# A change to a kernel

A Trainium2 kernel in raw Bass. Each change is traced through the code before it is run; then its result is given, and at the end why.

## The inputs

From the reference program:

~~~python
kernel_name = 'mk_gnn_preln_d4_gnn_r8_69f7ee'
~~~

The reference program's inputs, by name, type and shape:

~~~text
x: float32 [12500, 64]
src: int32 [200000]
dst: int32 [200000]
edge_attr_16: float32 [200000, 16]
edge_type_8: int32 [200000]
edge_weight: float32 [200000]
edge_weight1: float32 [200000, 1]
node_type_4: int32 [12500]
L0_gnn_Wk: float32 [4, 64, 64]
L0_gnn_Wq: float32 [4, 64, 64]
L0_gnn_Wv: float32 [4, 64, 64]
L0_gnn_Wa: float32 [4, 64, 64]
L0_gnn_rel_att: float32 [4, 8, 16, 16]
L0_gnn_rel_msg: float32 [4, 8, 16, 16]
L0_gnn_rel_pri: float32 [4, 8]
L1_gnn_Wa: float32 [64, 64]
L1_gnn_att_w: float32 [128, 1]
L1_gnn_Wg: float32 [64, 64]
L1_gnn_gate_w: float32 [192, 1]
L2_gnn_coeff: float32 [64, 4]
L3_gnn_W1: float32 [144, 64]
L3_gnn_b1: float32 [64]
L3_gnn_W2: float32 [144, 64]
L3_gnn_b2: float32 [64]
L3_gnn_W3: float32 [144, 64]
L3_gnn_b3: float32 [64]
~~~

## The kernel

This version passes the check below. Parts that the changes do not touch are left out, as marked.

~~~python
from contextlib import ExitStack
import numpy as np
import concourse.bass as bass
from concourse import mybir
ALU = mybir.AluOpType
ACT = mybir.ActivationFunctionType
AX = mybir.AxisListType.X
F32 = mybir.dt.float32
BF16 = mybir.dt.bfloat16
F16 = mybir.dt.float16
I32 = mybir.dt.int32
U32 = mybir.dt.uint32
P = 128
N = 12500
E = 200000
D = 64
H = 4
# ... lines 18 to 21 left out
T = -(-N // P)
NP = T * P
REST = N - (P - 1) * T
assert 0 < REST < T
# ... lines 26 to 30 left out
assert NC * C == J
EP = P * J
LAST = E - (P - 1) * J
assert NC % 2 == 0 and 0 < LAST < J and T % 2 == 0
# ... lines 35 to 38 left out
assert T % GRP == 0
GROUPS = T // GRP
LNG = 8
LNGS = -(-T // LNG)
HOT = GROUPS * P // 2
# ... lines 44 to 46 left out
RING = 28
STEP = 4
SHARE = 5
assert STAT <= P and J % STEP == 0 and RING % STEP == 0
EVEN = 112
BIG = 1e30
EPS = 1e-5
ROUND = float(3 * 2 ** 22)
R0 = D + 2 * H
R1 = D + 3 + D
# ... lines 57 to 66 stand in the diff
JP = SEGS * SEG
PART = 1569
PARTS = 8
assert PART * PARTS > P * T and 2 * (SEGS + 1) <= 512
def wait(eng, sem, value):
    if isinstance(value, int) and value <= 0:
        return
    eng.wait_ge(sem, value)
    if not isinstance(value, int) and eng is CARRIER.get("sync"):
        eng.sem_inc(CARRIER["passed"], 1)
# ... lines 77 to 84 left out
def sl(i, scale, offset, size):
    start = i * scale + offset
    return slice(start, start + size) if isinstance(start, int) else bass.ds(start, size)
# ... lines 88 to 91 left out
def alloc(nc, ctx):
    g = Gnn()
    def sb(name, shape, dt=F32):
        return ctx.enter_context(nc.sbuf_tensor(name, shape, dt))
# ... lines 96 to 104 left out
    g.first = sb("first", [P, 1], I32)
# ... lines 106 to 110 left out
    g.ident = sb("ident", [P, P])
# ... lines 112 to 115 left out
    g.Wkv = sb("Wkv", [P, 2, P])
# ... lines 117 to 124 left out
    g.Wt = sb("Wt", [P, 3, D])
# ... lines 126 to 129 left out
    def new_pool_sem(name):
        made.append(ctx.enter_context(nc.semaphore(f"pool{len(made)}_{name}")))
# ... lines 132 to 147 left out
def new_sem(nc, ctx, name):
    handle = ctx.enter_context(nc.semaphore(name))
    LAYER.append(handle)
    return handle
def pool_sem(g, name):
    return g.new_pool_sem(name)
# ... lines 154 to 161 left out
def view(g, at, *shape, dt=F32):
    n = int(np.prod(shape))
    if dt in (BF16, F16):
        ap = g.arena[:, at:at + -(-n // 2)].bitcast(dt)[:, 0:n]
        end = at + -(-n // 2)
    else:
        ap = g.arena[:, at:at + n]
        end = at + n
        if dt != F32:
            ap = ap.bitcast(dt)
    assert end <= ARENA, end
    if len(shape) == 2:
        ap = ap.rearrange("p (a b) -> p a b", b=shape[1])
    if len(shape) == 3:
        ap = ap.rearrange("p (a b c) -> p a b c", b=shape[1], c=shape[2])
    return ap, end
def kept_dst(g):
    return view(g, ARENA - JP, JP, dt=I32)[0]
def rows_of(flat, first, last):
    return flat[first * J:last * J].rearrange("(p j) -> p j", j=J)
NORM_OPS = 8
def norm_buffers(g, at):
    xs, at = view(g, at, GRP, D)
    mean, at = view(g, at, GRP)
    var, at = view(g, at, GRP)
    return (xs, mean, var), at
def norm_cols(nc, dve, g, i, bufs, s_n, s_root):
    v = nc.vector
    xs, mean, var = bufs
    cols, full = sl(i, GRP, 0, GRP), [P, GRP, D]
    done = lambda n: dve.wait_ge(s_n, i * NORM_OPS + n)
    v.tensor_scalar(xs, g.X[:, cols, :], 1.0 / D, None, ALU.mult).then_inc(s_n, 1)
    done(1)
    v.tensor_reduce(mean, xs, AX, ALU.add).then_inc(s_n, 1)
    done(2)
    v.tensor_tensor(g.H[:, cols, :], g.X[:, cols, :], mean.unsqueeze(2).to_broadcast(full), ALU.subtract)\
     .then_inc(s_n, 1)
    done(3)
    v.tensor_tensor(xs, g.H[:, cols, :], g.H[:, cols, :], ALU.mult).then_inc(s_n, 1)
    done(4)
    v.tensor_reduce(var, xs, AX, ALU.add).then_inc(s_n, 1)
    done(5)
# ... lines 204 to 206 left out
    done(7)
# ... lines 208 to 212 left out
def first_phase(nc, ctx, g, a):
    sem = lambda n: new_sem(nc, ctx, "fp_" + n)
    s_pad, s_din, s_xin, s_ein, s_w, s_wlate, s_wconv, s_zero = map(sem, (
# ... lines 216 to 220 left out
    s_n, s_root, s_hm, s_tr, s_ht, s_kv, s_kvc, s_q, s_tab, s_tca, s_qdone = map(sem, (
        "norm", "root", "masked", "turned", "turned_copied", "kv", "kv_copied", "q_copied", "tab", "tab_copied", "q_stored"))
    s_start, s_look, s_d, s_one = map(sem, ("starts", "ends_stored", "d", "types"))
    s_win = pool_sem(g, "windows")
    s_lkd = pool_sem(g, "looked")
    s_scat = pool_sem(g, "scattered")
# ... lines 227 to 229 left out
    assert GROUP % 2 == 0 and 0 < TAIL <= GROUP
# ... lines 231 to 238 left out
    assert AHEAD + FILLED * GROUP == BLANKS and FILLED < MIDDLE + 2
    S1 = SEGS + 1
    at = 0
    q, at = view(g, at, T, D)
    sq = q
    hm, at = view(g, at, GROUP, NT * D)
    ht, kv, tb = ([None] * 2 for _ in range(3))
    for b in range(2):
        ht[b], at = view(g, at, 2 * P)
        kv[b], at = view(g, at, P)
        tb[b], at = view(g, at, ET, 2 * D)
    zeros, at = view(g, at, J)
    prev, at = view(g, at, 1, dt=I32)
    ty, at = view(g, at, T, dt=I32)
    tyf, at = view(g, at, T)
    att, at = view(g, at, ET, D)
    attT, at = view(g, at, ET, D)
    pri, at = view(g, at, ET)
    waT, at = view(g, at, 2 * D)
    vecs, at = view(g, at, 8)
    a2cols, at = view(g, at, P)
    steps_at = at
    steps, at = view(g, at, PART * PARTS, dt=BF16)
    iota_i, at = view(g, at, PART, dt=I32)
    iota_h, at = view(g, at, PART, dt=F16)
# ... lines 264 to 266 left out
    begin_i, at = view(g, at, PARTS, dt=I32)
    begin, at = view(g, at, PARTS)
    heads, at = view(g, at, 1)
    limits, at = view(g, at, PARTS)
    bits, at = view(g, at, SEGS, dt=I32)
    samp, at = view(g, at, 2, S1, dt=BF16)
    delta, at = view(g, at, 2, S1, dt=BF16)
    dm, at = view(g, at, P)
    dm_b, at = view(g, at, P, dt=BF16)
    node_i, at = view(g, at, T1, dt=I32)
    node, at = view(g, at, T1)
    row, at = view(g, at, T1)
    inner_seg, at = view(g, at, T1)
    seg_i, at = view(g, at, T1, dt=I32)
    position, at = view(g, at, T1)
    part_i, at = view(g, at, 1, dt=I32)
    part, at = view(g, at, 1)
    look, at = view(g, at, 1, dt=I32)
    f, at = view(g, at, 8)
    dst_all = kept_dst(g)
    dst = dst_all[:, 0:J]
    assert at <= ARENA - JP, at
    window, over = view(g, steps_at, T1, SEG, dt=I32)
    window_l, over = view(g, over, T1, SEG, dt=BF16)
    assert over <= steps_at + PART * PARTS // 2
    src, idx8 = g.src[:, :], g.spread[:, :].bitcast(I32)
    mean, var, rstd, ends, start, has = (g.small[:, k, :] for k in (0, 1, 2, 3, 6, 7))
# ... lines 294 to 296 left out
    last = slice(P - 1, P)
    with ExitStack() as inner:
        bank = lambda n: inner.enter_context(nc.psum_tensor("fp_" + n, [P, 512], F32))
        ps_t = bank("turn")
        ps_k = [bank(f"kv{b}") for b in range(2)]
        ps_b = [[bank(f"tab{b}{k}") for k in range(2)] for b in range(2)]
        ps_s = bank("samples")
# ... lines 304 to 308 left out
        def _(sp):
            def load(out, in_, signal, slow=False):
                sp.dma_start(out, in_, allow_slow_non_contiguous=slow).then_inc(signal, 16)
            def edges_in(buf, flat, signal):
                load(buf[0:EVEN, :], rows_of(flat, 0, EVEN), signal)
                load(buf[EVEN:P - 1, :], rows_of(flat, EVEN, P - 1), signal)
                load(buf[last, 0:LAST], flat[(P - 1) * J:E].rearrange("(a j) -> a j", a=1), signal)
# ... lines 316 to 318 left out
            for p0, p1 in ((0, EVEN), (EVEN, P - 1)):
                load(g.X[p0:p1, :, :], a["x"][p0 * T:p1 * T, :].rearrange("(p t) f -> p t f", t=T), s_xin)
                load(ty[p0:p1, :], a["node_type_4"][p0 * T:p1 * T].rearrange("(p t) -> p t", t=T), s_xin)
            load(g.X[last, 0:REST, :], a["x"][(P - 1) * T:N, :].rearrange("(a t) f -> a t f", a=1), s_xin)
            load(ty[last, 0:REST], a["node_type_4"][(P - 1) * T:N].rearrange("(a t) -> a t", a=1), s_xin)
# ... lines 324 to 326 left out
            load(prev[1:P, :], a["dst"][0:(P - 1) * J].rearrange("(p j) -> p j", j=J)[:, J - 1:J], s_ein, slow=True)
# ... lines 328 to 337 left out
            for n in range(AHEAD):
                blank(slice(n, n + 1))
# ... lines 340 to 349 left out
            with sp.Fori(1, FILLED) as i:
                body(i, GROUP, filling=True)
            with sp.Fori(FILLED, MIDDLE + 2) as i:
                body(i, GROUP)
            for k in range(3):
# ... lines 355 to 360 stand in the diff
            wait(sp, s_start, 2)
            sp.dma_start(g.end_tab.rearrange("(p t) a -> p (t a)", t=T), g.end_i[:, :]).then_inc(s_look, 16)
            with sp.Fori(MIDDLE + 2, PAIRS - 1) as i:
# ... lines 364 to 370 stand in the diff
        @block.gpsimd
        def _(pool):
            pool.memset(g.ident[:, :], 0.0).then_inc(s_const, 1)
            pool.iota(iota_i, pattern=[[1, PART]], base=0, channel_multiplier=0).then_inc(s_const, 1)
            pool.iota(begin_i, pattern=[[PART, PARTS]], base=0, channel_multiplier=0).then_inc(s_const, 1)
# ... lines 376 to 378 left out
            pool.affine_select(out=g.ident[:, :], in_=g.ident[:, :], compare_op=ALU.not_equal, fill=1.0,
                               base=0, pattern=[[-1, P]], channel_multiplier=1).then_inc(s_const, 1)
            pool.wait_ge(s_const, 6)
            pool.affine_select(out=dm, in_=g.ident[:, :], compare_op=ALU.not_equal, fill=-1.0,
# ... lines 383 to 391 left out
            for t in range(T):
                if t == GROUP * (MIDDLE + 2):
                    pool.wait_ge(s_look, 16)
                    pool.indirect_dma_start(out=look, out_offset=None, in_=g.end_tab,
                                            in_offset=bass.IndirectOffsetOnAxis(ap=g.first[:, 0:1].bitcast(U32), axis=0))\
# ... lines 397 to 402 left out
        def _(act):
            def load(out, in_, signal=s_w, slow=False):
                act.dma_start(out, in_, allow_slow_non_contiguous=slow).then_inc(signal, 16)
            for k in range(NT):
                r = slice(k % 2 * D, k % 2 * D + D)
                load(g.Wkv[r, k // 2, 0:D], a["L0_gnn_Wk"][k])
                load(g.Wkv[r, k // 2, D:P], a["L0_gnn_Wv"][k])
                load(g.Wq[r, k // 2, :], a["L0_gnn_Wq"][k])
            act.wait_ge(s_pad, 2)
            for h in range(H):
                r = slice(h * HS, h * HS + HS)
                load(att[r, :, h * HS:h * HS + HS], a["L0_gnn_rel_att"][h].rearrange("t d o -> d t o"))
                load(g.Wrel[D + h * HS:D + h * HS + HS, :, D + h * HS:D + h * HS + HS],
                     a["L0_gnn_rel_msg"][h].rearrange("t d o -> d t o"))
                load(pri[r, :], a["L0_gnn_rel_pri"][h:h + 1, :].to_broadcast([HS, ET]))
            for k in range(NT):
                for half in (slice(0, D), slice(D, P)):
                    load(g.Wout[half, k * D:k * D + D], a["L0_gnn_Wa"][k], s_wlate)
            gw = a["L1_gnn_gate_w"]
            for r in (slice(0, D), slice(D, P)):
                load(g.W1[r, 0:D], a["L1_gnn_Wa"], s_wlate)
                load(g.W1[r, D:2 * D], a["L1_gnn_Wg"], s_wlate)
                load(g.W1[r, 2 * D + 1:2 * D + 2], gw[2 * D:3 * D, :], s_wlate)
                load(g.W1[r, 2 * D + 3:2 * D + 4], gw[0:D, :], s_wlate)
            load(vecs[0:D, 0:1], a["L1_gnn_att_w"][0:D, :], s_wlate)
            load(vecs[0:D, 1:2], a["L1_gnn_att_w"][D:2 * D, :], s_wlate)
            load(g.w2row[:, :], gw[D:2 * D, :].rearrange("d one -> one d").to_broadcast([P, D]), s_wlate, slow=True)
# ... lines 430 to 432 left out
            root(0, slice(0, EARLY))
            def copy_turned(i, x):
                act.wait_ge(s_tr, i * GROUP + (x + 1))
                wait(act, s_kv, i * GROUP + (x - 1))
                nc.scalar.copy(ht[x % 2], ps_t[:, 0:2 * P]).then_inc(s_ht, 1)
            def copy_kv(i, x):
# ... lines 439 to 441 left out
                nc.scalar.copy(kv[b], ps_k[b][:, 0:P]).then_inc(s_kvc, 1)
                nc.scalar.copy(q[:, sl(i, GROUP, x, 1), :].rearrange("p a f -> p (a f)"), ps_k[b][:, P:P + D])\
                  .then_inc(s_q, 1)
            def copy_tab(i, x):
# ... lines 446 to 448 left out
                for k in range(2):
                    ins = nc.scalar.copy(tb[b][:, :, k * D:k * D + D], ps_b[b][k][:, :].rearrange("p (e c) -> p e c", c=D))
# ... lines 451 to 461 left out
            root(1, slice(EARLY, T))
# ... lines 463 to 466 left out
        def _(pe):
# ... lines 468 to 472 left out
            for n, ts in enumerate(RUNS):
                wait(pe, s_less, n - 1)
                for slot, t in enumerate(ts):
# ... lines 476 to 480 left out
            for t in range(ET):
                ins = nc.tensor.transpose(ps_att[0:D, t, :], att[0:D, t, :], g.ident[0:D, 0:D])
# ... lines 483 to 487 left out
            def turn(i, x):
# ... lines 489 to 491 left out
                for k in range(2):
                    ins = nc.tensor.transpose(ps_t[:, k * P:k * P + P], hm[:, x, 2 * k * D:2 * k * D + 2 * D],
                                              g.ident[:, :])
                ins.then_inc(s_tr, 1)
            def project(i, x):
# ... lines 497 to 500 left out
                for k in range(2):
                    nc.tensor.matmul(ps_k[b][:, 0:P], g.Wkv[:, k, :], ht[b][:, k * P:k * P + P],
                                     start=(k == 0), stop=(k == 1))
                for k in range(2):
                    ins = nc.tensor.matmul(ps_k[b][:, P:P + D], ht[b][:, k * P:k * P + P], g.Wq[:, k, :],
                                           start=(k == 0), stop=(k == 1))
                ins.then_inc(s_kv, 1)
            def relate(i, x):
# ... lines 509 to 511 left out
                for k in range(2):
                    r = slice(k * D, k * D + D)
# ... lines 514 to 533 left out
            nc.tensor.transpose(ps_w[:, 0:P], g.allT[:, :], g.ident[:, :])
            nc.tensor.transpose(ps_w[0:D, P:P + D], g.W1[0:D, 0:D], g.ident[0:D, 0:D]).then_inc(s_late, 1)
# ... lines 536 to 540 left out
        def _(dve):
# ... lines 542 to 562 left out
            v.tensor_copy(g.first[:, :], dst[:, 0:1])
# ... lines 564 to 584 left out
            for n, ts in enumerate(RUNS):
# ... lines 586 to 638 left out
            early, rest = slice(0, EARLY), slice(EARLY, T)
# ... lines 640 to 682 left out
            v.tensor_scalar(ends, position[:, 1:T1], 1.0 + EP, None, ALU.subtract).then_inc(s_d, 1)
# ... lines 684 to 688 left out
            v.tensor_tensor(ends, ends, has, ALU.mult)
# ... lines 690 to 692 left out
            v.tensor_scalar(g.end_i[:, :], ends, float(EP), None, ALU.add).then_inc(s_start, 1)
# ... lines 694 to 733 left out
def to_psum(nc, act, copies, s_flags):
    for to, of in copies:
        ins = nc.scalar.copy(to, of)
    ins.then_inc(s_flags, 1)
def attention_edges_phase(nc, ctx, g):
    sem = lambda n: new_sem(nc, ctx, "ae_" + n)
# ... lines 740 to 743 left out
    s_gath = [pool_sem(g, f"gathered{b}") for b in range(2)]
    s_first = pool_sem(g, "first")
    s_flags, s_den = sem("flags"), sem("weights")
    at = 0
# ... lines 748 to 750 left out
    qin, at = view(g, at, C, D)
    out, at = view(g, at, C, R0)
    qt, at = view(g, at, D, C1)
    mix, at = view(g, at, D, C1)
    a_, at = view(g, at, C, H)
    args_flat, at = view(g, at, 2 * C1 * H)
    args = args_flat.rearrange("p (a b h) -> p a b h", a=2, h=H)
    wts, at = view(g, at, C, H)
    ends, at = view(g, at, 2, 2 * H)
# ... lines 760 to 762 left out
    with nc.psum_tensor("ae_keep", [P, HF * C1], F32) as keep, nc.psum_tensor("ae_work", [P, HF * C1], F32) as work, \
            nc.psum_tensor("ae_prob", [P, C, H], F32) as prob_t, nc.Block() as block:
# ... lines 765 to 768 left out
        def _(pool):
            pool.indirect_dma_start(out=mix[:, :, :].rearrange("p f j -> p (f j)")[:, 0:D], out_offset=None, in_=g.q_tab,
                                    in_offset=bass.IndirectOffsetOnAxis(ap=g.first[:, 0:1].bitcast(U32), axis=0))\
# ... lines 772 to 785 left out
        def _(act):
            def take(c):
                cols = slice(c * C, c * C + C)
                wait(act, s_prod, 2 * c)
                nc.scalar.copy(keeps[:, :, 1:C1], g.keep[:, cols].unsqueeze(1).to_broadcast([P, HF, C])).then_inc(s_flags, 1)
                act.wait_ge(s_qin, 16 * (c + 1))
                nc.scalar.copy(qt[:, :, 1:C1], qin.rearrange("p j f -> p f j")).then_inc(s_qt, 1)
# ... lines 793 to 798 left out
            for c in range(NC):
# ... lines 800 to 808 left out
                nc.scalar.copy(mix[:, :, 0], mix[:, :, C]).then_inc(s_chained, 1)
                nc.scalar.copy(out[:, :, 0:D].rearrange("p j f -> p f j"), mix[:, :, 1:C1]).then_inc(s_copied, 1)
        @block.vector
        def _(dve):
# ... lines 813 to 815 left out
            v.memset(ends[:, 1, 0:H], 0.0)
            v.memset(ends[:, 1, H:2 * H], -BIG).then_inc(s_init, 1)
# ... lines 818 to 885 left out
def carry_phase(nc, ctx, g, tag, rows, width, last, soft, peak=None):
    sem = lambda n: new_sem(nc, ctx, tag + "_" + n)
    s_v, s_pe, s_a, s_put = map(sem, ("v", "pe", "a", "put"))
    s_row = pool_sem(g, "fixed_rows")
    at = ARENA - 13 * (P + 2)
    bufs = []
    for _ in range(11):
        x, at = view(g, at, P + 1)
        bufs.append(x)
    rep, carry_m, carry_s, decay, own, own_s, back_m, back_s, top, row_rep, peak_carry = bufs
    row, _ = view(g, ARENA - 13 * (P + 2) - 140, width)
    with nc.psum_tensor(tag + "_t", [P, 512], F32) as ps, nc.psum_tensor(tag + "_b", [P, 512], F32) as pb, \
            nc.Block() as block:
        first, count = soft[0:2]
# ... lines 900 to 917 left out
        def _(pe):
# ... lines 919 to 921 left out
            if group2:
                k0, k = group2
                nc.tensor.transpose(ps[0:k, 2 * P:3 * P], last[:, k0:k0 + k], g.ident[:, :]).then_inc(s_pe, 1)
            else:
                nc.tensor.transpose(ps[0:count, 2 * P:3 * P], last[:, 0:count], g.ident[:, :]).then_inc(s_pe, 1)
# ... lines 927 to 986 left out
def attention_end_phase(nc, ctx, g, agg):
    sem = lambda n: new_sem(nc, ctx, "ao_" + n)
    s_v, s_msg, s_tr, s_ht, s_mm, s_x = map(sem, ("v", "messages", "turned", "turned_copied", "multiplied", "x"))
# ... lines 990 to 993 left out
    s_end = [pool_sem(g, f"ends{n}") for n in range(GROUPS)]
    g.s_scattered = pool_sem(g, "scattered")
    W = 132
    HALF = GRP // 2
    at = T * R0
    sel, at = view(g, at, GRP, NT * D)
    ht, rows, msg = ([None] * 2 for _ in range(3))
    for b in range(2):
        ht[b], at = view(g, at, P)
        rows[b], at = view(g, at, GRP, W)
        msg[b], at = view(g, at, GRP, D)
    den, at = view(g, at, GRP, H)
    upd, at = view(g, at, GRP, D)
    dots, at = view(g, at, GRP, D)
    norm, at = norm_buffers(g, at)
# ... lines 1009 to 1016 left out
    with ExitStack() as inner:
        bank = lambda n: inner.enter_context(nc.psum_tensor("ao_" + n, [P, 512], F32))
        ps_t = [bank(f"t{b}") for b in range(2)]
        ps_o = [[bank(f"o{b}{z}") for z in range(2)] for b in range(2)]
# ... lines 1021 to 1023 left out
        def _(pool):
            for i in range(GROUPS):
                for t in range(i * GRP, i * GRP + GRP):
                    at = bass.IndirectOffsetOnAxis(ap=g.end_i[:, t:t + 1].bitcast(U32), axis=0)
                    pool.indirect_dma_start(out=agg[:, t, :], out_offset=None, in_=g.rows0, in_offset=at)\
                        .then_inc(s_end[i], 16)
# ... lines 1030 to 1047 left out
        def _(dve):
            v = nc.vector
            def take(i):
                cols = slice(i * GRP, i * GRP + GRP)
                dve.wait_ge(s_end[i], 16 * GRP)
# ... lines 1053 to 1062 left out
            def give(i):
                cols = slice(i * GRP, i * GRP + GRP)
                for z, ys in enumerate(TWOS):
                    dve.wait_ge(s_mm, i * HALF + ys[-1] + 1)
                    k = len(ys)
                    for b in range(2):
                        tiles = slice(2 * ys[0] + b, 2 * ys[-1] + b + 1, 2)
# ... lines 1070 to 1098 left out
        def _(act):
            def copy_turned(n):
                act.wait_ge(s_tr, n + 1)
                nc.scalar.copy(ht[n % 2], ps_t[n % 2][:, 0:P]).then_inc(s_ht, 1)
# ... lines 1103 to 1130 left out
        def _(pe):
            def turn(n, pair):
                wait(pe, s_ht, n - 1)
                nc.tensor.transpose(ps_t[n % 2][:, 0:P], pair, g.ident[:, :]).then_inc(s_tr, 1)
# ... lines 1135 to 1173 left out
def turn_pairs(pe, act, i, turn, multiply, copy, s_ready, s_tr, s_ht, s_mm, free=False):
    n = GRP // 2
    if act is not None:
        for y in range(n):
# ... lines 1178 to 1180 left out
            copy(y).then_inc(s_ht, 1)
# ... lines 1182 to 1193 left out
def gated_edges_phase(nc, ctx, g):
    sem = lambda n: new_sem(nc, ctx, "ge_" + n)
# ... lines 1196 to 1199 left out
    s_gath = [pool_sem(g, f"gathered{b}") for b in range(2)]
    at = 0
    rin = [None] * 2
    for b in range(2):
        rin[b], at = view(g, at, C, G1)
    out, at = view(g, at, C, R1)
    peak, at = view(g, at, D, C1)
    mix, at = view(g, at, D, C1)
    e, at = view(g, at, C)
    u, at = view(g, at, C)
    args, at = view(g, at, 2, C1)
    wts, at = view(g, at, C)
    ends, at = view(g, at, 2, 3)
    DEN, U, M, GM = D, D + 1, D + 2, D + 3
    s_flags, s_den = sem("flags"), sem("weights")
    s_first, s_sin, s_spread = pool_sem(g, "first"), sem("spread_in"), sem("spread")
    fv, at = view(g, at, 1)
    dest = g.rows1[0:EP, :].rearrange("(p j) f -> p j f", p=P)
    with nc.psum_tensor("ge_pen", [P, HF * C1], F32) as pen_flat, nc.psum_tensor("ge_decay", [P, HF * C1], F32) as decay_flat, \
            nc.psum_tensor("ge_small", [P, 2, C], F32) as few, nc.Block() as block:
# ... lines 1220 to 1238 left out
        def _(act):
            act.wait_ge(s_init, 1)
            for c in range(NC):
# ... lines 1242 to 1244 left out
                nc.scalar.copy(pre, g.pre[:, cols]).then_inc(s_flags, 1)
# ... lines 1246 to 1250 left out
                nc.scalar.copy(peak[:, :, 0], peak[:, :, C])
                nc.scalar.copy(mix[:, :, 0], mix[:, :, C]).then_inc(s_chained, 1)
                nc.scalar.copy(out[:, :, GM:R1].rearrange("p j f -> p f j"), peak[:, :, 1:C1])
                nc.scalar.copy(out[:, :, 0:D].rearrange("p j f -> p f j"), mix[:, :, 1:C1]).then_inc(s_copied, 1)
        @block.vector
        def _(dve):
# ... lines 1257 to 1261 left out
            v.memset(ends[:, 1, 0:2], 0.0)
            v.memset(ends[:, 1, 2:3], -BIG).then_inc(s_init, 1)
# ... lines 1264 to 1270 left out
            for c in range(NC):
                b = c % 2
                r, cols = rin[b], slice(c * C, c * C + C)
                old = ends[:, 1 - b, :]
# ... lines 1275 to 1322 left out
def gated_end_phase(nc, ctx, g, a, agg):
    sem = lambda n: new_sem(nc, ctx, "po_" + n)
    s_v, s_a, s_n, s_root, s_g, s_gsum = map(sem, ("v", "a", "norm", "root", "g", "g_sums"))
    s_pad, s_load, s_tabd, s_sin, s_w, s_prep = map(sem, ("pad", "load", "tabd", "spread_in", "w", "prepared"))
# ... lines 1327 to 1332 left out
    s_end = [pool_sem(g, f"ends{n}") for n in range(GROUPS)]
    s_scat, s_first = pool_sem(g, "scattered"), pool_sem(g, "first")
    full = [P, GRP, D]
    OPS = 10
    at = T * R1
    prod, at = view(g, at, GRP, D)
    rden, at = view(g, at, GRP)
    deg1, at = view(g, at, GRP)
    mean, at = view(g, at, GRP)
    gate, at = view(g, at, GRP)
    norm, at = norm_buffers(g, at)
    early = at
    at = early
    hi, at = view(g, at, J)
    lo, at = view(g, at, J, dt=BF16)
    w6, at = view(g, at, J)
    iota_hi, at = view(g, at, HOT, dt=F16)
    iota_lo, at = view(g, at, LOW, CN, dt=BF16)
    second, at = view(g, at, D)
    mask, at = view(g, at, GRP)
    fv, at = view(g, at, 1)
    one, at = view(g, at, 1)
# ... lines 1355 to 1359 left out
    quot, at = view(g, 0, J)
    near_q, at = view(g, at, J)
    assert at <= early
    ring, at = view(g, 0, RING, HOT, dt=BF16)
# ... lines 1364 to 1368 left out
    second_wide, at = view(g, at, 2 * P, CN, dt=BF16)
    assert at <= early
# ... lines 1371 to 1373 left out
    assert P * CN <= T * D
    at = 0
    u_sb, at = view(g, at, GROUPS, P)
# ... lines 1377 to 1381 left out
    def group(n):
        return slice(n * GRP, n * GRP + GRP)
    def u_of(x):
        return ps_u[0:STAT, x, 0:half].rearrange("k (m s) -> k s m", s=GROUPS)
    with ExitStack() as inner:
        bank = lambda n: inner.enter_context(nc.psum_tensor("po_" + n, [P, 512], F32))
        ps_u = inner.enter_context(nc.psum_tensor("po_u", [P, 2, 512], F32))
        ps_x = [inner.enter_context(nc.psum_tensor(f"po_x{b}", [P, 2, 512], F32)) for b in range(2)]
        half = HOT
        block = inner.enter_context(nc.Block())
        @block.gpsimd
        def _(pool):
            def ends(i):
                for t in range(i * GRP, i * GRP + GRP):
                    at = bass.IndirectOffsetOnAxis(ap=g.end_i[:, t:t + 1].bitcast(U32), axis=0)
                    pool.indirect_dma_start(out=agg[:, t, :], out_offset=None, in_=g.rows1, in_offset=at)\
                        .then_inc(s_end[i], 16)
# ... lines 1399 to 1404 left out
            ends(0)
            for i in range(1, GROUPS):
                ends(i)
# ... lines 1408 to 1412 left out
            pool.indirect_dma_start(out=fv, out_offset=None, in_=g.s_tab,
                                    in_offset=bass.IndirectOffsetOnAxis(ap=g.first[:, 0:1].bitcast(U32), axis=0))\
                .then_inc(s_first, 16)
        @block.sync
        def _(sp):
# ... lines 1418 to 1424 left out
            for i in range(3):
                for k, of in enumerate((0, 2, 3)):
                    p0 = (i * 3 + k) * GRP
                    sp.dma_start(g.spread_poly[p0:p0 + GRP, 0:D], row(of), allow_slow_non_contiguous=True)\
# ... lines 1429 to 1441 left out
        def _(act):
# ... lines 1443 to 1446 left out
            def pieces(c, i):
                b, cols = c % 2, slice(c * CN, c * CN + CN)
                if i == 0:
                    act.wait_ge(s_d, min(c, 1) + 1)
                    wait(act, s_stat, c - 1)
                    for k in range(3):
                        ins = nc.scalar.copy(piece[b][:, k, :], data[k][:, cols])
                else:
                    act.wait_ge(s_left, 2 * c + i)
                    ins = nc.scalar.copy(piece[b][:, 3 * i:3 * i + 3, :], left[i - 1][:, :, :])
# ... lines 1457 to 1461 left out
            def near(m):
# ... lines 1463 to 1465 left out
                nc.scalar.activation(ring[:, n % RING, :], away[m % 2], ACT.Relu, scale=-1.0, bias=one[:, 0:1])\
# ... lines 1467 to 1470 left out
            for m in range(SHARED):
# ... lines 1472 to 1478 left out
                if c + 1 < NCN:
                    for i, at_j in enumerate((18, 23, 29) if c else (29, 34, 39)):
# ... lines 1481 to 1483 left out
            nc.scalar.copy(u_sb[0:STAT, 0:GROUPS:2, 0:P:2], u_of(0)[:, 0:4, :])
            nc.scalar.copy(u_sb[0:STAT, 1:GROUPS:2, 1:P:2], u_of(0)[:, 4:GROUPS, :]).then_inc(s_u, 1)
            def square(n):
                tiles = group(n)
                act.wait_ge(s_sub, n + 1)
                wait(act, s_var, n - 1)
                k = tiles.stop - tiles.start
                nc.scalar.activation(sq[n % 2][:, 0:k, :], g.H[:, tiles, :], ACT.Square).then_inc(s_sq, 1)
# ... lines 1492 to 1494 left out
            def relu(n):
                act.wait_ge(s_rstd, n + 1)
                for t in range(group(n).start, group(n).stop):
                    ins = nc.scalar.activation(g.H[:, t, :], g.H[:, t, :], ACT.Relu, scale=var[:, t:t + 1])
                ins.then_inc(s_h, 1)
            for n in range(GROUPS + 2):
# ... lines 1501 to 1504 left out
                if n >= 2:
                    relu(n - 2)
        @block.tensor
        def _(pe):
            for c in range(NCN):
                pe.wait_ge(s_stat, c + 1)
                for j in range(CN):
# ... lines 1512 to 1516 left out
                    for x in range(2):
                        ins = nc.tensor.matmul(ps_u[:, x, 0:half], wide[c % 2][:, x * P:x * P + P, j], ring[:, n % RING, :],
# ... lines 1519 to 1522 left out
            for n in range(GROUPS):
                wait(pe, s_x, n - 1)
                for x in range(2):
                    ins = nc.tensor.matmul(ps_x[n % 2][:, x, 0:half], u_sb[0:STAT, n, :],
                                           g.spread_poly[0:STAT, x * half:x * half + half], start=True, stop=True)
                ins.then_inc(s_upd, 1)
        @block.vector
        def _(dve):
# ... lines 1531 to 1534 left out
            def body(i):
                cols = slice(i * GRP, i * GRP + GRP)
                done = lambda n: dve.wait_ge(s_v, i * OPS + n)
                dve.wait_ge(s_end[i], 16 * GRP)
# ... lines 1539 to 1542 left out
                done(1)
# ... lines 1544 to 1546 left out
                done(2)
                v.tensor_tensor(mean, agg[:, cols, D + 1], deg1, ALU.mult)
                v.tensor_tensor(gate, gate, g.small[:, 7, cols], ALU.add).then_inc(s_v, 1)
                done(3)
                v.tensor_tensor(gate, gate, mean, ALU.add).then_inc(s_v, 1)
                done(4)
# ... lines 1553 to 1555 left out
                done(6)
                v.reciprocal(gate, gate).then_inc(s_v, 1)
                done(7)
                v.tensor_tensor(gate, gate, rden, ALU.mult).then_inc(s_v, 1)
                done(8)
                v.tensor_tensor(agg[:, cols, 0:D], agg[:, cols, 0:D], gate.unsqueeze(2).to_broadcast(full), ALU.mult)\
                 .then_inc(s_v, 1)
                done(9)
                v.tensor_tensor(g.X[:, cols, :], g.X[:, cols, :], agg[:, cols, 0:D], ALU.add).then_inc(s_v, 1)
                done(10)
# ... lines 1566 to 1588 left out
            v.tensor_reduce(mask[0:STAT, :], g.ident[0:STAT, 0:STAT].rearrange("p (m l) -> p l m", l=GRP), AX, ALU.add)
# ... lines 1590 to 1594 left out
            def lows(c):
                wait(dve, s_stat, c - 1)
                cols = slice(c * CN, c * CN + CN)
                v.tensor_tensor(hot_lo[c % 2], iota_lo, lo[:, cols].unsqueeze(1).to_broadcast([P, LOW, CN]),
                                ALU.is_equal).then_inc(s_hot_lo, 1)
            def leave(c, i):
                b, cols = c % 2, slice(c * CN, c * CN + CN)
# ... lines 1602 to 1618 left out
            def hot(n):
# ... lines 1620 to 1623 left out
                v.tensor_scalar(ring[:, n % RING, :], iota_hi, hi[:, n:n + 1], None, ALU.is_equal).then_inc(s_hot, 1)
# ... lines 1625 to 1635 left out
            for cols in (slice(0, CN), slice(CN, J)):
# ... lines 1637 to 1663 left out
            def centre(n):
                tiles = group(n)
                k = tiles.stop - tiles.start
                x = g.X[:, tiles, :]
                dve.wait_ge(s_upd, n + 1)
                v.tensor_tensor(x.rearrange("p (h t) f -> p h (t f)", h=2), x.rearrange("p (h t) f -> p h (t f)", h=2),
                                ps_x[n % 2][:, :, 0:half], ALU.add).then_inc(s_x, 1)
                dve.wait_ge(s_x, n + 1)
                v.tensor_reduce(mu[:, tiles], x, AX, ALU.add).then_inc(s_mean, 1)
                dve.wait_ge(s_mean, 2 * n + 1)
                v.tensor_scalar(mu[:, tiles], mu[:, tiles], 1.0 / D, None, ALU.mult).then_inc(s_mean, 1)
                dve.wait_ge(s_mean, 2 * n + 2)
                v.tensor_tensor(g.H[:, tiles, :], x, mu[:, tiles].unsqueeze(2).to_broadcast([P, k, D]), ALU.subtract)\
                 .then_inc(s_sub, 1)
            def spread_of(n):
                tiles = group(n)
                k = tiles.stop - tiles.start
                dve.wait_ge(s_sq, n + 1)
                v.tensor_reduce(var[:, tiles], sq[n % 2][:, 0:k, :], AX, ALU.add).then_inc(s_g, 1)
                dve.wait_ge(s_g, n + 1)
                v.tensor_scalar(var[:, tiles], var[:, tiles], 1.0 / D, EPS, ALU.mult, ALU.add).then_inc(s_var, 1)
            def inverse(n):
                dve.wait_ge(s_sd, n + 1)
                v.reciprocal(var[:, group(n)], var[:, group(n)]).then_inc(s_rstd, 1)
            for n in range(GROUPS + 2):
                if n < GROUPS:
                    centre(n)
                if 1 <= n <= GROUPS:
# ... lines 1692 to 1701 stand in the diff
    s_in, s_copied, s_st, s_chained = map(sem, ("taken", "copied", "stored", "chained"))
    s_scaled, s_tr, s_ht, s_mm, s_z = map(sem, ("scaled", "turned", "turned_copied", "multiplied", "z"))
    s_last, s_chain, s_back, s_put, s_degs, s_zx = map(sem, ("last_turned", "chain", "carry_back", "put", "degs", "zx"))
    s_ctr, s_cht, s_cmm, s_sum, s_relu, s_out = map(sem, (
        "rows_turned", "rows_copied", "rows_multiplied", "summed", "relu", "out"))
# ... lines 1707 to 1719 stand in the diff
    for b in range(2):
# ... lines 1721 to 1729 stand in the diff
    last = rows[:, C - 1, :]
    dest = table_rows[0:EP, :].rearrange("(p j) f -> p j f", p=P)
    flat = a["edge_attr_16"]
    attrs = flat[0:(P - 1) * J, :].rearrange("(p j) f -> p j f", j=J)
    last_attrs = flat[(P - 1) * J:E, :].rearrange("(p j) f -> p j f", j=LAST)
    with ExitStack() as inner:
# ... lines 1736 to 1743 stand in the diff
            gather_columns(pool, g.tab3, g.src, rin, s_gath, s_in)
            fix = bass.IndirectOffsetOnAxis(ap=g.fix[:, 0:1].bitcast(U32), axis=0)
            pool.wait_ge(s_st, 16 * NC)
            pool.indirect_dma_start(out=row, out_offset=None, in_=table_rows, in_offset=fix).then_inc(s_row, 16)
            pool.wait_ge(s_put, 1)
# ... lines 1749 to 1756 stand in the diff
        @block.sync
        def _(sp):
            def load_attrs(c):
                b = c % 2
                cols = slice(c * C, c * C + C)
                sp.dma_start(ea[b][0:EVEN, :, :], attrs[0:EVEN, cols, :]).then_inc(s_ea[b], 16)
                sp.dma_start(ea[b][EVEN:P - 1, :, :], attrs[EVEN:P - 1, cols, :]).then_inc(s_ea[b], 16)
                n = min(LAST - c * C, C)
                if n > 0:
                    sp.dma_start(ea[b][P - 1:P, 0:n, :], last_attrs[:, c * C:c * C + n, :]).then_inc(s_ea[b], 16)
            wait(sp, s_init, 1)
            if k == 0:
                for c in range(2):
                    load_attrs(c)
            for c in range(NC):
                wait(sp, s_in, c + 1)
                if k == 0 and c + 2 < NC:
                    load_attrs(c + 2)
# ... lines 1775 to 1783 stand in the diff
                      .then_inc(s_out, 16)
                    n_out += 1
                else:
                    wait(sp, s_sum, done)
                    for p0, p1 in ((0, EVEN), (EVEN, P - 1)):
                        sp.dma_start(out_rows[p0 * T:p1 * T, :].rearrange("(p t) f -> p t f", t=T)[:, t0:t1, :],
                                     g.X[p0:p1, t0:t1, :]).then_inc(s_out, 16)
                        n_out += 1
                    if t0 < REST:
                        whole = min(t1, REST)
                        sp.dma_start(out_rows[(P - 1) * T + t0:(P - 1) * T + whole, :].rearrange("(a t) f -> a t f", a=1),
                                     g.X[P - 1:P, t0:whole, :]).then_inc(s_out, 16)
# ... lines 1796 to 1798 left out
        def _(act):
            def take(c):
                b, cols = c % 2, slice(c * C, c * C + C)
                act.wait_ge(s_init, 2)
                wait(act, s_rows, c)
                nc.scalar.copy(keeps[:, :, 1:C1], g.keep[:, cols].unsqueeze(1).to_broadcast([P, HF, C])).then_inc(s_flags, 1)
                if c:
                    nc.scalar.copy(chain[:, :, 0], chain[:, :, C]).then_inc(s_chained, 1)
                    act.wait_ge(s_chained, c)
                act.wait_ge(s_gath[b], (c // 2 + 1) * 16 * C)
                if k == 0:
                    act.wait_ge(s_ea[b], 16 * sum(2 + (LAST > x * C) for x in range(b, c + 1, 2)))
                    nc.scalar.copy(chain[:, D:R3, 1:C1], ea[b].rearrange("p j f -> p f j"))
                nc.scalar.copy(chain[:, 0:D, 1:C1], rin[b].rearrange("p j f -> p f j")).then_inc(s_in, 1)
            def give(c):
                act.wait_ge(s_rows, c + 1)
                wait(act, s_st, 16 * c)
                nc.scalar.copy(rows.rearrange("p j f -> p f j"), chain[:, :, 1:C1]).then_inc(s_copied, 1)
            def scale(t):
                b = t % 2
                wait(act, s_tr, t - 1)
                ins = nc.scalar.activation(hd[b][:, 0:D], g.H[:, t, :], ACT.Copy, scale=g.deg[:, t:t + 1])
                if k:
                    ins = nc.scalar.copy(hd[b][:, D:K17], g.E17[:, t, :])
                ins.then_inc(s_scaled, 1)
            def copy_turned(t):
# ... lines 1825 to 1827 left out
                nc.scalar.copy(ht[b][0:K_Z, 0:P], ps_t[b][0:K_Z, 0:P]).then_inc(s_ht, 1)
            def copy_z(t):
                b = t % 2
                act.wait_ge(s_mm, t + 1)
                nc.scalar.copy(z[:, t, :], ps_o[b][:, 0:D]).then_inc(s_z, 1)
            scale(0)
            for c in range(NC):
                take(c)
                for t in range(c * BATCH, min(c * BATCH + BATCH, T)):
                    if t + 1 < T:
                        scale(t + 1)
                    copy_turned(t)
                    if t:
                        copy_z(t - 1)
                if c * BATCH < T <= c * BATCH + BATCH:
# ... lines 1843 to 1861 stand in the diff
                b = t % 2
                pe.wait_ge(s_scaled, t + 1)
                wait(pe, s_ht, t - 1)
                nc.tensor.transpose(ps_t[b][0:K_Z, 0:P], hd[b][:, 0:K_Z], g.ident[:, :]).then_inc(s_tr, 1)
            turn(0)
            for t in range(T):
# ... lines 1868 to 1872 left out
                nc.tensor.matmul(ps_o[b][:, 0:D], ht[b][0:K_Z, 0:P], g.Wz[0:K_Z, k, :], start=True, stop=True)\
# ... lines 1874 to 1876 left out
            nc.tensor.transpose(ps_t[0][0:width, 0:P], last, g.ident[:, :]).then_inc(s_last, 1)
            pe.wait_ge(s_chain, 2)
            nc.tensor.transpose(ps_t[1][:, 0:width], carry[0:width, 0:P], g.ident[0:width, 0:width]).then_inc(s_back, 1)
            pe.wait_ge(s_z, T)
            pe.wait_ge(s_put, 1)
# ... lines 1882 to 1903 stand in the diff
            for b in range(2):
                v.memset(ea[b], 0.0)
            v.memset(carry[:, 0:1], 0.0).then_inc(s_chain, 1)
            v.memset(chain[:, :, 0], 0.0).then_inc(s_init, 1)
            v.memset(keeps[:, :, 0], 0.0).then_inc(s_init, 1)
            flat = chain.rearrange("p f j -> p (f j)")
            for c in range(NC):
                dve.wait_ge(s_flags, c + 1)
# ... lines 1912 to 1919 left out
            v.tensor_tensor_scan(out=carry[0:width, 1:P + 1], data0=g.allT[0:width, :], data1=ps_t[0][0:width, 0:P],
                                 initial=0.0, op0=ALU.mult, op1=ALU.add).then_inc(s_chain, 1)
            if k == 0:
                dve.wait_ge(s_st, 16 * NC)
                v.tensor_copy(cat[:, :, K17 - 1], g.deg[:, :]).then_inc(s_degs, 1)
            dve.wait_ge(s_back, 1)
            dve.wait_ge(s_row, 16)
            v.tensor_tensor(row, row, ps_t[1][:, 0:width], ALU.add).then_inc(s_put, 1)
            dve.wait_ge(s_z, T)
# ... lines 1929 to 1941 stand in the diff
    with ExitStack() as whole:
        g = alloc(nc, whole)
        CARRIER["sync"] = nc.sync
        CARRIER["passed"] = whole.enter_context(nc.semaphore("sync_passed"))
        with ExitStack() as ctx:
# ... lines 1947 to 1970 left out
    to, _ = view(g, ARENA - 13 * (P + 2) - 140 - 140, width)
# ... lines 1972 to 1995 left out
~~~

## The check

Each version is built for the chip and then run in the instruction-level simulator with its race detector on. The run must end, and the outputs must be finite and agree with the reference within bounds. A version can fail by a data race, a semaphore race, a deadlock, NaN or inf, wrong values, a read of memory that it has not written, or a refusal by the build. The simulator fills memory that was never written with NaN and refuses most reads of bytes that still belong to an earlier tile. The race detector takes semaphore waits and drains, with what follows from them, as order. Queue order serves between TensorE's matmuls and transposes, except in the row-tile case below; on another engine it does not order a compute instruction's write after an earlier compute instruction's read, whatever the distance. It also counts as data races, when nothing orders them, two engines on one PSUM bank and 32-partition quadrant, reads included; two matmuls from different row tiles of one tiling mode into one bank and quadrant; and two Pool instructions in which different Q7 cores both read or both write the same 16 partitions, the cores being counted from each operand's start partition. A wait on an engine's compute instruction covers its earlier compute instructions. Most reads of SBUF or PSUM bytes last written under another tensor's name are refused, padding included.

## Change 1, to the kernel above

~~~diff
--- before.py
+++ after.py
@@ -57,10 +57,8 @@
 R3 = D + ED
 G1 = 2 * D + 2
 K17 = D + ED + 1
-QUAD = 4
-QUADS = -(-T // QUAD)
 BATCH = 3
-BATCHES = -(-QUADS // BATCH)
+UNIT = 8
 ARENA = 25600
 SEG = 32
 SEGS = -(-J // SEG)
@@ -355,6 +353,8 @@
                 wk = a[f"L3_gnn_W{k + 1}"]
                 load(g.Wz[0:D, k, :], wk[0:D, :], s_wconv)
                 load(g.Wt[0:D, k, :], wk[D:2 * D, :], s_wconv)
+                if k:
+                    load(g.Wt[D:P, k, :], wk[D:2 * D, :], s_wconv)
                 to = g.Wz if k else g.Wt
                 load(to[D:D + ED, k, :], wk[2 * D:2 * D + ED, :], s_wconv)
                 load(to[D + ED:K17, k, :], a[f"L3_gnn_b{k + 1}"].rearrange("(a f) -> a f", a=1), s_wconv)
@@ -364,7 +364,7 @@
                 body(i, GROUP)
             body(PAIRS - 1, TAIL)
             wait(sp, s_look, 16)
-            wait(sp, s_wconv, 16 * 12)
+            wait(sp, s_wconv, 16 * 14)
             wait(sp, s_qdone, 16 * PAIRS)
             for b in range(2):
                 wait(sp, s_st[b], 16 * (T // 2))
@@ -1692,10 +1692,14 @@
                     spread_of(n - 1)
                 if n >= 2:
                     inverse(n - 2)
-def quad_tiles(q):
-    return range(q * QUAD, min((q + 1) * QUAD, T))
-def batch_tiles(n):
-    return n * BATCH * QUAD, min((n + 1) * BATCH * QUAD, T)
+def units_of(sizes):
+    first = 0
+    units = []
+    for n in sizes:
+        units.append(range(first, first + n))
+        first += n
+    assert first == T
+    return units
 def conv_layer(nc, ctx, g, a, k, out_rows):
     sem = lambda n: new_sem(nc, ctx, f"cv{k}_" + n)
     s_init, s_flags, s_rows = map(sem, ("init", "flags", "rows"))
@@ -1707,13 +1711,16 @@
     s_ea = [sem(f"attrs{b}") for b in range(2)]
     s_gath = [pool_sem(g, f"gathered{b}") for b in range(2)]
     s_row = pool_sem(g, "fixed_rows")
-    s_end = [pool_sem(g, f"ends{n}") for n in range(BATCHES)]
+    paired = k > 0
+    units = units_of([UNIT] * 11 + [4, 4, 2])
+    ring = 3 if paired else 2
+    s_end = [pool_sem(g, f"ends{n}") for n in range(len(units))]
     width = R3 if k == 0 else D
     table_rows = g.rows3 if k == 0 else g.rows3b
     K_Z = D if k == 0 else K17
     K_T = K17 if k == 0 else D
     at = 0
-    rin, ea, hd, ht = ([None] * 2 for _ in range(4))
+    rin, ea, hd = ([None] * 2 for _ in range(3))
     for b in range(2):
         rin[b], at = view(g, at, C, D)
     rows, at = view(g, at, C, width)
@@ -1721,9 +1728,12 @@
         ea[b], at = view(g, at, C, ED)
     chain, at = view(g, at, width, C1)
     z, at = view(g, at, T, D)
+    turned = UNIT * P // (2 if paired else 1)
     for b in range(2):
         hd[b], at = view(g, at, K17)
-        ht[b], at = view(g, at, QUAD * P)
+    ht = [None] * ring
+    for b in range(ring):
+        ht[b], at = view(g, at, turned)
     carry, at = view(g, at, P + 1)
     row, at = view(g, at, width)
     cat, at = view(g, at, T, K_T)
@@ -1736,8 +1746,8 @@
         bank = lambda n, w=512: inner.enter_context(nc.psum_tensor(f"cv{k}_{n}", [P, w], F32))
         keep = bank("keep", HF * C1)
         keeps = keep[:, :].rearrange("p (f j) -> p f j", j=C1)
-        ps_t = [bank(f"t{b}") for b in range(2)]
-        ps_o = [bank(f"o{b}") for b in range(2)]
+        ps_t = [bank(f"t{b}", turned) for b in range(ring)]
+        ps_o = [bank(f"o{b}") for b in range(ring)]
         block = inner.enter_context(nc.Block())
         @block.gpsimd
         def _(pool):
@@ -1749,8 +1759,8 @@
             pool.indirect_dma_start(out=table_rows, out_offset=fix, in_=row, in_offset=None).then_inc(s_row, 16)
             pool.wait_ge(s_row, 32)
             pool.wait_ge(s_last, 1)
-            for n in range(BATCHES):
-                for t in range(*batch_tiles(n)):
+            for n, tiles in enumerate(units):
+                for t in tiles:
                     ends = bass.IndirectOffsetOnAxis(ap=g.end_i[:, t:t + 1].bitcast(U32), axis=0)
                     pool.indirect_dma_start(out=cat[:, t, 0:width], out_offset=None, in_=table_rows, in_offset=ends)\
                         .then_inc(s_end[n], 16)
@@ -1775,9 +1785,9 @@
                 wait(sp, s_copied, c + 1)
                 sp.dma_start(dest[:, c * C:c * C + C, :], rows).then_inc(s_st, 16)
             n_out = 0
-            for n in range(BATCHES):
-                t0, t1 = batch_tiles(n)
-                done = min((n + 1) * BATCH, QUADS)
+            for n, tiles in enumerate(units):
+                t0, t1 = tiles.start, tiles.stop
+                done = n + 1
                 if k < 2:
                     wait(sp, s_relu, done)
                     sp.dma_start(g.tab3.rearrange("(p t) f -> p t f", t=T)[:, t0:t1, :], g.H[:, t0:t1, :])\
@@ -1843,19 +1853,20 @@
                     copy_z(T - 1)
                 give(c)
             def relu(q):
-                tiles = quad_tiles(q)
+                tiles = units[q]
                 act.wait_ge(s_sum, q + 1)
                 h = g.H[:, tiles[0]:tiles[-1] + 1, :].rearrange("p t f -> p (t f)")
                 nc.scalar.activation(h, h, ACT.Relu).then_inc(s_relu, 1)
-            for q in range(QUADS):
-                n = len(quad_tiles(q)) * P
+            depth = P if paired else K_T
+            for q, tiles in enumerate(units):
+                n = len(tiles) * P // (2 if paired else 1)
                 act.wait_ge(s_ctr, q + 1)
-                wait(act, s_cmm, q - 1)
-                nc.scalar.copy(ht[q % 2][0:K_T, 0:n], ps_t[q % 2][0:K_T, 0:n]).then_inc(s_cht, 1)
+                wait(act, s_cmm, q - ring + 1)
+                nc.scalar.copy(ht[q % ring][0:depth, 0:n], ps_t[q % ring][0:depth, 0:n]).then_inc(s_cht, 1)
                 if q and k < 2:
                     relu(q - 1)
             if k < 2:
-                relu(QUADS - 1)
+                relu(len(units) - 1)
         @block.tensor
         def _(pe):
             def turn(t):
@@ -1882,22 +1893,34 @@
             if k == 0:
                 pe.wait_ge(s_degs, 1)
             def turn_rows(q):
-                tiles = quad_tiles(q)
-                pe.wait_ge(s_end[q // BATCH], 16 * (batch_tiles(q // BATCH)[1] - batch_tiles(q // BATCH)[0]))
-                wait(pe, s_cht, q - 1)
-                for x, t in enumerate(tiles):
-                    ins = nc.tensor.transpose(ps_t[q % 2][0:K_T, x * P:x * P + P], cat[:, t, :], g.ident[:, :])
+                tiles = units[q]
+                pe.wait_ge(s_end[q], 16 * len(tiles))
+                wait(pe, s_cht, q - ring + 1)
+                if paired:
+                    for x, t in enumerate(tiles[::2]):
+                        ins = nc.tensor.transpose(ps_t[q % ring][:, x * P:x * P + P], cat[:, t:t + 2, :].rearrange("p a f -> p (a f)"),
+                                                  g.ident[:, :])
+                else:
+                    for x, t in enumerate(tiles):
+                        ins = nc.tensor.transpose(ps_t[q % ring][0:K_T, x * P:x * P + P], cat[:, t, :], g.ident[:, :])
                 ins.then_inc(s_ctr, 1)
-            turn_rows(0)
-            for q in range(QUADS):
-                if q + 1 < QUADS:
-                    turn_rows(q + 1)
+            def multiply_rows(q):
                 pe.wait_ge(s_cht, q + 1)
-                wait(pe, s_sum, q - 1)
-                for x, t in enumerate(quad_tiles(q)):
-                    ins = nc.tensor.matmul(ps_o[q % 2][:, x * D:x * D + D], ht[q % 2][0:K_T, x * P:x * P + P],
-                                           g.Wt[0:K_T, k, :], start=True, stop=True)
+                wait(pe, s_sum, q - ring + 1)
+                for x, t in enumerate(units[q]):
+                    if paired:
+                        r = slice(x % 2 * D, x % 2 * D + D)
+                        of, weights = ht[q % ring][r, x // 2 * P:x // 2 * P + P], g.Wt[r, k, :]
+                    else:
+                        of, weights = ht[q % ring][0:K_T, x * P:x * P + P], g.Wt[0:K_T, k, :]
+                    ins = nc.tensor.matmul(ps_o[q % ring][:, x * D:x * D + D], of, weights, start=True, stop=True)
                 ins.then_inc(s_cmm, 1)
+            for q in range(ring - 1):
+                turn_rows(q)
+            for q in range(len(units)):
+                if q + ring - 1 < len(units):
+                    turn_rows(q + ring - 1)
+                multiply_rows(q)
         @block.vector
         def _(dve):
             v = nc.vector
@@ -1929,13 +1952,13 @@
             if k == 2:
                 v.tensor_tensor(z, z, g.X[:, :, :], ALU.add).then_inc(s_zx, 1)
                 dve.wait_ge(s_zx, 1)
-            for q in range(QUADS):
-                tiles = quad_tiles(q)
-                cols = slice(tiles[0], tiles[-1] + 1)
+            for q, tiles in enumerate(units):
+                cols = slice(tiles.start, tiles.stop)
                 dve.wait_ge(s_cmm, q + 1)
                 ins = v.tensor_tensor((g.H if k < 2 else g.X)[:, cols, :].rearrange("p t f -> p (t f)"),
                                       z[:, cols, :].rearrange("p t f -> p (t f)"),
-                                      ps_o[q % 2][:, 0:len(tiles) * D], ALU.add).then_inc(s_sum, 1)
+                                      ps_o[q % ring][:, 0:len(tiles) * D], ALU.add)
+                ins.then_inc(s_sum, 1)
                 if k == 0:
                     v.tensor_copy(g.E17[:, cols, 0:ED], cat[:, cols, D:D + ED])
 def graph_layers(nc, a, out):
~~~

### Trace

1. The hunks, in order.
- Constants: `QUAD`, `QUADS`, `BATCHES` go; `UNIT = 8` comes; `BATCH` stays.
- `first_phase` loads: for `k` 1 and 2 a second copy of `wk[D:2 * D, :]` goes to `g.Wt[D:P, k, :]` on `s_wconv`.
- The final `s_wconv` wait goes from `16 * 12` to `16 * 14`.
- `units_of` replaces `quad_tiles` and `batch_tiles`.
- `paired = k > 0`, 14 units, `ring` 3 or 2, one `s_end` Pool semaphore per unit.
- `ht` leaves the two-slot list; it gets `ring` slots of `turned` columns in the arena.
- `ps_t` gets `ring` tensors of `turned` columns, `ps_o` gets `ring` banks.
- Pool gathers into `cat` count on `s_end[n]` per unit.
- Sync stores wait for `s_relu` or `s_sum` at `n + 1`.
- ScalarE copies `ps_t` to `ht` over `depth` partitions, waiting for `s_cmm` at `q - ring + 1`.
- TensorE: `turn_rows` transposes tile pairs when paired; `multiply_rows` takes operands from partitions 0 or 64.
- VectorE adds `ps_o[q % ring]` per unit.

2. Sizes. T = ceil(12500/128) = 98, and 11·8 + 4 + 4 + 2 = 98, so `assert first == T` holds. Units are 0-7, ..., 80-87, 88-91, 92-95, 96-97; all have even length, so `tiles[::2]` pairs every tile. The old QUADS was 25 and BATCHES 9, so `s_end` grows from 9 to 14 per layer. Some of the lines that make semaphores are left out, so the semaphore total cannot be formed.

3. Weights. Is the new wait count right? Each `k` had four loads, 12 in all; two more make 14, matching `16 * 14`. Does the new load overlap another write of `g.Wt`? `to = g.Wz if k else g.Wt` sends the rows D to K17 into `g.Wz` for `k` 1 and 2, and the new load is skipped for `k` 0. `g.Wt` is `[P, 3, D]`, so `g.Wt[64:128, k, :]` is in bounds and has one writer.

4. PSUM space. For `k` 0, `turned` = 8·128 = 1024 fp32, two banks each: 4 banks for `ps_t`, 2 for `ps_o`. For `k` 1 and 2, `turned` = 512: 3 + 3 banks. Both take 6 of 8, leaving 2 for `keep`. HF and C1 are left out; the attention phase holds two tensors of `HF * C1` columns plus a third, so each is at most 3 banks, and the printed lines do not fix whether it is 2 or 3. For `k` 0 each transpose writes 128 columns at x·128, inside one bank. The ScalarE copy of 1024 columns reads two banks; the Trainium skill, "Advanced Engine Details and Errata", says trn2 allows one instruction to read several banks.

5. Arena. `ht` was 2·512 = 1024 columns; it becomes 2·1024 = 2048 for `k` 0 and 3·512 = 1536 otherwise. C and ED are left out, so the total against ARENA = 25600 cannot be formed.

6. Gathers and transposes. `pe.wait_ge(s_end[q], 16 * len(tiles))` gives 128 for unit 0, 64 for unit 11, 32 for unit 13, each the full count on its own semaphore. When paired, K_T = D = 64 = `width`, so `cat[:, t:t + 2, :]` is 128 contiguous gathered columns; the transpose puts tile t on partitions 0-63 and tile t+1 on 64-127. Can `turn_rows(q)` overwrite a slot still being copied? `wait(pe, s_cht, q - ring + 1)` with ring 3: q = 3 waits for 1, the copy of unit 0 from slot 0; q = 13 waits for 11, the copy of unit 10 from slot 1. Closed. The first use of `ps_t[1]` follows `pe.wait_ge(s_put, 1)`, which covers VectorE's read of it.

7. The `ht` copy. It waits `s_ctr` at q + 1 and reads n = 512, 256 or 128 columns, which are exactly those transposed for 8, 4 or 2 tiles, on all 128 partitions. Its write into `ht[q % ring]` waits `s_cmm` at q − 2, the matmuls of unit q − 3, the last readers of that slot. For `k` 0 the wait is q − 1 with ring 2, the matmuls of unit q − 2.

8. Deadlock? With ring 3 TensorE runs turn 0, turn 1, then turn 2, multiply 0, turn 3, multiply 1. Turn 3 needs `s_cht` ≥ 1, already met by multiply 0. Copy q needs multiply q − 3, issued earlier. `relu(q - 1)` after copy q needs `s_sum` ≥ q, hence multiply q − 1, which needs only copy q − 1 and turn q + 1 (copy q − 2). No cycle forms, and `s_relu` and `s_sum` both reach 14 for the last store.

9. `multiply_rows` against VectorE. `wait(pe, s_sum, q - ring + 1)` orders the write of `ps_o[q % ring]` after the add of unit q − ring; `dve.wait_ge(s_cmm, q + 1)` orders the add after the unit's last matmul. Eight outputs of 64 columns fill 512 columns, one bank.

10. The paired matmuls among themselves, layer `k` = 1, q = 0.
- x = 0: `r` = 0:64, `ht[0][0:64, 0:128]` with `g.Wt[0:64, 1, :]`, output `ps_o[0][:, 0:64]`.
- x = 1: `r` = 64:128, `ht[0][64:128, 0:128]` with `g.Wt[64:128, 1, :]`, output `ps_o[0][:, 64:128]`.
- x = 2 returns to rows 0:64, output columns 128:192, and so on to x = 7.

The values are right in intent: tile t+1 meets the copied weights. Are these different row tiles? The Trainium skill, "TensorE: Matmul & The Clock Gate", says the row of the tile position comes from the partition where both operands start. So x = 0 sits at row 0 and x = 1 at row 64, both with K = 64 and M = 128, one tiling mode. Both outputs span all 128 partitions of the single bank `ps_o[0]`, so they share all four quadrants. What orders them? The loop `for x, t in enumerate(units[q])` holds no wait and no drain, and only the last matmul carries `then_inc(s_cmm, 1)`. The check accepts TensorE queue order except across row tiles of one tiling mode that write one bank and quadrant. The Trainium skill, "PSUM — Partial Sum Buffer", states that different row tiles cannot access one bank at the same time and that software must synchronise them; disjoint columns do not help. This is a bank conflict by the check's own rule. Layer `k` = 0 keeps every operand at partition 0 and is free of it.

11. Remaining places. `copy_turned` and the first matmul loop use `ht[b][0:K_Z, 0:P]` and `ps_o[b]` with b in 0 and 1, both within either ring. `pe.wait_ge(s_z, T)` puts ScalarE's reads of `ps_o` before the unit matmuls. The stores cover t0:t1 for all 14 units; the final `s_out` wait is left out.

12. Weighing. The counts, rings and written ranges close. PSUM, arena and semaphore totals rest on lines left out and show no overflow in the printed ones. The fault of step 10 is certain on every schedule: matmuls x = 0 and x = 1 of unit 0 in layer `k` = 1 write one bank from row tiles 0 and 64 with nothing but queue order. The forecast is that layer 0 runs clean and the race detector reports that pair as a data race.

Verdict before the run: it fails with a data race (chance of passing: 4 in 100).

### Result

The version failed with a data race.

~~~text
PsumBankConflict: PSUM bank conflict (core 0): PE WRITE(cv1_o0) and the earlier PE WRITE(cv1_o0) both use PSUM bank 5, partitions 0-31, and nothing orders them: the earlier instruction is PE instruction #5056 and engine PE is only synchronized with PE instructions through #5047. PSUM collision: two Tensor Engine matmuls from different row tiles (stationary operands at SBUF partitions 0 and 64, tiling mode 64x128) write the same PSUM bank quadrant (partitions 0-127 and 0-127) without ordering. The PE array runs different row tiles of one tiling mode concurrently; on trn2 this is NRT error 1004 (PSUM_COLLISION) at 4 or more fp32 columns per matmul and silently wrong sums at 1-2 columns.
Prior Instruction I-47215 :  PE Matmult wait:S[cv1_rows_copied]>=1 out=[dt.float32@cv1_o0_set:[[512, 128], [1, 64]]] in=[dt.float32@Wt_set+64:[[192, 64], [1, 64]], dt.float32@arena_set+13122:[[25600, 64], [1, 128]]] start_tensor_calc=True stop_tensor_calc=True tile_size=(64, 128) tile_position=(0, 0) 
Current Instruction I-47216 :  PE Matmult out=[dt.float32@cv1_o0_set+64:[[512, 128], [1, 64]]] in=[dt.float32@Wt_set+12352:[[192, 64], [1, 64]], dt.float32@arena_set+1651522:[[25600, 64], [1, 128]]] start_tensor_calc=True stop_tensor_calc=True tile_size=(64, 128) tile_position=(64, 0) 
~~~

## Trying a fix

Step 10 found this fault. I-47215 and I-47216 are its matmuls x = 0 and x = 1: tile positions (0, 0) and (64, 0), both into `cv1_o0`, bank 5; PE is ordered only through #5047. Here each row tile gets its own bank, and a third ring slot would leave none.

~~~diff
--- before.py
+++ after.py
@@ -1714,5 +1714,6 @@
     paired = k > 0
     units = units_of([UNIT] * 11 + [4, 4, 2])
-    ring = 3 if paired else 2
+    ring = 2
+    halves = 2 if paired else 1
     s_end = [pool_sem(g, f"ends{n}") for n in range(len(units))]
     width = R3 if k == 0 else D
@@ -1748,5 +1749,5 @@
         keeps = keep[:, :].rearrange("p (f j) -> p f j", j=C1)
         ps_t = [bank(f"t{b}", turned) for b in range(ring)]
-        ps_o = [bank(f"o{b}") for b in range(ring)]
+        ps_o = [bank(f"o{b}") for b in range(ring * halves)]
         block = inner.enter_context(nc.Block())
         @block.gpsimd
@@ -1914,5 +1915,7 @@
                     else:
                         of, weights = ht[q % ring][0:K_T, x * P:x * P + P], g.Wt[0:K_T, k, :]
-                    ins = nc.tensor.matmul(ps_o[q % ring][:, x * D:x * D + D], of, weights, start=True, stop=True)
+                    y = x // halves
+                    ins = nc.tensor.matmul(ps_o[q % ring * halves + x % halves][:, y * D:y * D + D], of, weights,
+                                           start=True, stop=True)
                 ins.then_inc(s_cmm, 1)
             for q in range(ring - 1):
@@ -1956,7 +1959,9 @@
                 cols = slice(tiles.start, tiles.stop)
                 dve.wait_ge(s_cmm, q + 1)
-                ins = v.tensor_tensor((g.H if k < 2 else g.X)[:, cols, :].rearrange("p t f -> p (t f)"),
-                                      z[:, cols, :].rearrange("p t f -> p (t f)"),
-                                      ps_o[q % ring][:, 0:len(tiles) * D], ALU.add)
+                for b in range(halves):
+                    some = slice(tiles.start + b, tiles.stop, halves)
+                    ins = v.tensor_tensor((g.H if k < 2 else g.X)[:, some, :], z[:, some, :],
+                                          ps_o[q % ring * halves + b][:, 0:len(tiles) // halves * D]
+                                          .rearrange("p (t f) -> p t f", f=D), ALU.add)
                 ins.then_inc(s_sum, 1)
                 if k == 0:
~~~

Even and odd tiles now write separate banks, so no output bank sees two row tiles in the unit loop. Two `ps_t` banks plus four `ps_o` banks still make six beside `keep`. The waits follow `ring`, as layer 0 already ran. VectorE adds each parity with a stepped slice, and the second add carries `s_sum`. The remaining risks are a stepped slice of one tile in the last unit and faults hidden in later paired code. Chance of passing: 88 in 100.

The patched version passed the check.

The run confirms that splitting `ps_o` by row tile, with `ring` = 2, passes all three layers; it was not run on a chip. This cures the fault: even and odd tiles still pair in one transpose and may still overlap. It gives up the third `ht`, `ps_t` and output slot, so paired layers turn rows one unit ahead instead of two. That `keep` takes no more than two banks rested on left-out `HF` and `C1`; the pass bears it out. Separate banks are one way to meet the rule, not the only one: a wait that orders the two row tiles' matmuls would also meet it.

## Why change 1 failed

The rule is in the message and in the PSUM page cited at step 10: different row tiles may not use one bank at once, and software must order them. Before the change every matmul of this loop took `ht[q % 2][0:K_T, ...]` and `g.Wt[0:K_T, k, :]`, both from partition 0, so queue order was enough.

A chip would be harmed: that page reports error 1004 from 4 fp32 columns per matmul, and these write 64 (not run on a chip).

The trace in hindsight. Step 10 decided it, down to the pair of matmuls. One clause of step 8 is false as written: multiply q − 1 does not need only copy q − 1 and turn q + 1, since `wait(pe, s_sum, q - ring + 1)` also makes it wait for the add of unit q − 4 with ring 3. That add depends on an earlier multiply, so the finding of no cycle stands.

Steps 2, 4 and 5 left the semaphore, PSUM and arena totals open on left-out lines. These totals are fixed when the kernel is built, and the build accepted the failing version. The patched version keeps six banks beside `keep`, needs less arena in the paired layers and adds no semaphore. Step 11 rested on `b` in `copy_turned` and in the first matmul loop and on the final `s_out` wait, all left out. Layer 2 was first reached in the patched version, and no second fault showed.

To carry over. When a change packs two tiles onto partition halves and slices matmul operands from partition 0 and partition 64, check where the outputs go. Matmuls from different row tiles of one tiling mode into one PSUM bank and quadrant can collide even at disjoint columns, and TensorE queue order does not separate them; a wait between them or separate banks does.
